# A change to a kernel

A Trainium2 kernel in raw Bass. Each change is traced through the code before it is run; then its result is given, and at the end why.

## The inputs

From the reference program:

~~~python
kernel_name = 'mk_seq_postln_d2_jaxref_r8_f1b02a'
~~~

The reference program's inputs, by name, type and shape:

~~~text
L0_attn_x: float32 [4, 1024, 128]
L0_attn_mask: int32 [4, 256]
L0_attn_Wq: float32 [128, 128]
L0_attn_bq: float32 [128]
L0_attn_Wk: float32 [128, 128]
L0_attn_bk: float32 [128]
L0_attn_Wv: float32 [128, 128]
L0_attn_bv: float32 [128]
L0_attn_Wo: float32 [128, 128]
L0_attn_bo: float32 [128]
L0_ffn_Wq: float32 [128, 2560]
L0_ffn_Wkv: float32 [128, 5120]
L0_ffn_Ws: float32 [128, 40]
L0_ffn_Wd: float32 [128, 40]
L0_ffn_Wo: float32 [64, 640]
L1_attn_Wq: float32 [128, 128]
L1_attn_bq: float32 [128]
L1_attn_Wk: float32 [128, 128]
L1_attn_bk: float32 [128]
L1_attn_Wv: float32 [128, 128]
L1_attn_bv: float32 [128]
L1_attn_Wo: float32 [128, 128]
L1_attn_bo: float32 [128]
L1_ffn_w_r: float32 [128, 1]
L1_ffn_b_r: float32 [1]
L1_ffn_W1: float32 [128, 512]
L1_ffn_b1: float32 [512]
L1_ffn_W2: float32 [512, 128]
L1_ffn_b2: float32 [128]
~~~

## The kernel

This version passes the check below. Parts that the changes do not touch are left out, as marked.

~~~python
import concourse.bass as bass
from concourse import mybir
from contextlib import ExitStack, nullcontext
F32 = mybir.dt.float32
F32R = mybir.dt.float32r
BF16 = mybir.dt.bfloat16
I32 = mybir.dt.int32
ALU = mybir.AluOpType
ACT = mybir.ActivationFunctionType
AX = mybir.AxisListType
P = 128
B, T, D = 4, 1024, 128
NT = T // P
HALF = 512
LN_EPS = 1e-5
H = 16
HD = D // H
ONE = 1
class Steps:
    def __init__(self, eng, sem, base=0):
        self.eng, self.sem, self.base, self.n = eng, sem, base, 0
    def done(self, ins):
        ins.then_inc(self.sem, 1)
        self.n += 1
        return ins
    def settle(self):
        self.eng.wait_ge(self.sem, self.base + self.n)
    def settle_apart(self):
        self.settle()
        self.eng.sem_inc(self.sem, 1)
        self.n += 1
    def link(self, ins):
        self.done(ins)
        self.settle()
def layer_norm_parts(nc, st, y, out, stats, mv, rs, tmp):
    for half in range(2):
        for t in range(4 * half, 4 * half + 4):
            st.done(nc.vector.bn_stats(stats[:, t, :], y[:, t, :]))
        yield
    st.settle_apart()
    for t in range(NT):
        st.done(nc.vector.bn_aggr(mv[:, t, :], stats[:, t, :]))
    st.settle()
    yield
    var = tmp[:, 0, :]
    half_step = tmp[:, 1, :]
    st.link(nc.vector.tensor_scalar(var, mv[:, :, 1], LN_EPS, None, ALU.add))
    st.link(nc.vector.tensor_scalar(rs[:, :].bitcast(I32), var.bitcast(I32), -0.5, float(0x5F3759DF),
                                    ALU.mult, ALU.add))
    for _ in range(3):
        st.link(nc.vector.tensor_tensor(half_step, rs[:, :], rs[:, :], ALU.mult))
        st.link(nc.vector.scalar_tensor_tensor(half_step, half_step, -0.5, var, ALU.mult, ALU.mult))
        st.link(nc.vector.scalar_tensor_tensor(rs[:, :], half_step, 1.5, rs[:, :], ALU.add, ALU.mult))
        yield
    for half in range(2):
        for t in range(4 * half, 4 * half + 4):
            st.done(nc.vector.tensor_scalar(out[:, t, :], y[:, t, :], mv[:, t, 0:1], rs[:, t:t + 1],
                                            ALU.subtract, ALU.mult))
        yield
def layer_norm(nc, st, y, out, stats, mv, rs, tmp):
    st.settle()
    for _ in layer_norm_parts(nc, st, y, out, stats, mv, rs, tmp):
        pass
LN_PARTS = 8
LN_STEPS = 3 * NT + 3 + 9
class Signals:
    def __init__(self, nc):
        self.nc, self.held, self.handles = nc, ExitStack(), []
    def names(self, tag):
        def sem(name):
            self.handles.append(self.held.enter_context(self.nc.semaphore(tag + name)))
            return self.handles[-1]
        return sem
    def clear(self, eng):
        numbers = sorted(handle.num for handle in self.handles)
        first = 0
        for n in range(1, len(numbers) + 1):
            if n == len(numbers) or numbers[n] != numbers[n - 1] + 1:
                eng.sem_clear(range(numbers[first], numbers[n - 1] + 1))
                first = n
    def release(self):
        self.held.close()
class Programs:
    def sync(self, body):
        self.sync_body = body
    def gpsimd(self, body):
        self.gpsimd_body = body
    def scalar(self, body):
        self.scalar_body = body
    def tensor(self, body):
# ... lines 91 to 97 stand in the diff
    nc.vector.tensor_scalar(ok, recips, SAFE_LOW, None, ALU.is_ge).then_inc(judged, 1)
    yield
    dve.wait_ge(judged, 1)
    nc.vector.scalar_tensor_tensor(ok, recips, SAFE_HIGH, ok, ALU.is_le, ALU.mult).then_inc(judged, 1)
    yield
    dve.wait_ge(judged, 2)
    nc.vector.reduce_sum(good[:, 0:1], ok, AX.X).then_inc(judged, 1)
def turn_counts(nc, pe, judged, good, ident, row):
    pe.wait_ge(judged, 3)
    nc.tensor.matmul(row, good[:, 0:1], ident[:, :], start=True, stop=True).then_inc(judged, 1)
def raise_flag(nc, dve, judged, row, total, count, flag):
    dve.wait_ge(judged, 4)
    nc.vector.reduce_sum(total[0:1, 0:1], row, AX.X).then_inc(judged, 1)
    dve.wait_ge(judged, 5)
    nc.vector.tensor_scalar(flag, total[0:1, 0:1], float(count), None, ALU.is_lt).then_inc(judged, 1)
    dve.wait_ge(judged, 6)
class ExpertFront:
    NH, E, DH, TOP = 8, 5, 64, 3
    NG = 2 * NH
    HALF_W = 3 * DH // 2 * E
    FIRST_STEPS = 2 + 4 + 2 * (E - 1) + 4 + 1 + 4
    GATE_STEPS = 4 + (E - 1) + 4 + 1 + 3
    GATE_ROUNDS = {(1, 0), (1, 1), (1, 3), (2, 0), (2, 1), (2, 2), (2, 3), (3, 0), (3, 3), (4, 0), (4, 1), (4, 2), (4, 3), (5, 0), (5, 1), (5, 2)}
    MIRROR_ROUNDS, PICK_ROUND = ((2, 3), (3, 0), (3, 1), (3, 2)), (5, 1)
    HALVES = ((0, HALF), (HALF, T))
    def __init__(self, nc, ctx, signals, I, tag):
        NH, E, NG = self.NH, self.E, self.NG
        self.nc, self.I, self.tag = nc, I, tag
        held = lambda name, shape: ctx.enter_context(nc.sbuf_tensor(tag + name, shape, F32))
        self.picked, self.xT = held("picked", [P, 2, NT, NH * E]), held("xT", [P, T])
        self.base = self.end = nc.sbuf_base
        sb, sem = self.place, signals.names(tag)
        self.w = sb("w", [P, 2, 2, 2, self.HALF_W], F32R)
        self.raw_w = sb("raw_w", [P, 2, self.HALF_W])
        self.wg = sb("wg", [P, NG * E])
        self.xh, self.xl = sb("xh", [P, 2, T], F32R), sb("xl", [P, 2, T], F32R)
        self.gate = sb("gate", [P, NT, NG * E])
        self.g15 = sb("g15", [P, 2, NT, NH, 3, E])
        self.beats = sb("beats", [P, NT * NG, E, E], BF16)
        self.mask = sb("mask", [P, NT * NG, E])
        self.w_in, self.raw_in, self.w_high, self.w_low = map(sem, ("w_in", "raw_in", "w_high", "w_low"))
        self.w_kept, self.w_back = ([sem(f"{name}{par}") for par in range(2)] for name in ("w_kept", "w_back"))
        self.split_w = nc.dram_tensor(tag + "split_w", [NH, P, 2, 2, self.HALF_W], F32).ap()
        self.clear, self.x_high, self.x_low, self.steps = map(sem, ("clear", "x_high", "x_low", "steps"))
        self.added, self.mirrored, self.picked_in = map(sem, ("added", "mirrored", "picked_in"))
    def place(self, name, shape, dt=F32):
        tensor = self.nc.alloc_sbuf_tensor_at(self.tag + name, shape, dt, offset=self.end)
        size = 2 if dt == BF16 else 4
        for n in shape[1:]:
            size *= n
        self.end += -(-size // 32) * 32
        return tensor.ap()
    def load_gates(self, sp):
        at = self.NH * self.E
        sp.dma_start(self.wg[:, 0:at], self.I["L0_ffn_Ws"]).then_inc(self.w_in, 16)
        sp.dma_start(self.wg[:, at:], self.I["L0_ffn_Wd"]).then_inc(self.w_in, 16)
    def load_weights(self, sp, n, h):
        if n:
            sp.wait_ge(self.w_low, n)
        sp.dma_start(self.raw_w[:, :, :], self.I["L0_ffn_W"][h]).then_inc(self.raw_in, 16)
    def keep_weights(self, sp, n):
        sp.wait_ge(self.w_low, n + 1)
        sp.dma_start(self.split_w[n], self.w[:, n % 2, :, :, :].bitcast(F32)).then_inc(self.w_kept[n % 2], 16)
    def reload_weights(self, sp, n):
        if n == self.NH:
            for par in range(2):
                sp.wait_ge(self.w_kept[par], 16 * self.NH // 2)
        sp.dma_start(self.w[:, n % 2, :, :, :].bitcast(F32), self.split_w[n % self.NH]).then_inc(self.w_back[n % 2], 16)
    def weights_ready(self, pe, n):
        if n < self.NH:
            pe.wait_ge(self.w_low, n + 1)
        else:
            pe.wait_ge(self.w_back[n % 2], 16 * ((n - self.NH) // 2 + 1))
    def high_weights(self, act, n, par):
        act.wait_ge(self.raw_in, 16 * (n + 1))
        if n >= 2:
            act.wait_ge(self.w_kept[par], 16 * (n // 2))
        self.nc.scalar.copy(self.w[:, par, 0, :, :], self.raw_w[:, :, :]).then_inc(self.w_high, 1)
    def low_weights(self, pool, n, par):
        pool.wait_ge(self.w_high, n + 1)
# ... lines 178 to 202 left out
    def later_gate_parts(self, dve, b):
        nc, gate, beats, mask = self.nc, self.gate, self.beats, self.mask
        NH, E, NG, DH = self.NH, self.E, self.NG, self.DH
# ... lines 206 to 238 left out
    def gate_parts(self, dve):
        b = 0
        nc, gate, beats, mask, picked = self.nc, self.gate, self.beats, self.mask, self.picked
        NH, E, NG, DH = self.NH, self.E, self.NG, self.DH
# ... lines 243 to 773 left out
def switch_attention(nc, x, kept, ps, ident, I, place, signals, past, front, lead, recips, with_max, tag):
    NH, E, DH, TOP = 8, 5, 64, 3
# ... lines 776 to 783 left out
    with ctx:
# ... lines 785 to 809 left out
        LAST = B * NH - 1
# ... lines 811 to 821 left out
        proj_ps, mult, tok_rdy, tok_side, side_step = map(sem, ("proj_ps", "mult", "tok_rdy", "tok_side", "side_step"))
# ... lines 823 to 826 left out
        acc_sb, sum_ps, recip_rdy, accT_ps, o_rdy = map(sem, ("acc_sb", "sum_ps", "recip_rdy", "accT_ps", "o_rdy"))
# ... lines 828 to 837 left out
        ACC0 = ACCT0 = SUMT0 = O0 = SHARE0 = Z0 = ZT0 = 1
# ... lines 839 to 917 left out
        def _(pool):
# ... lines 919 to 944 left out
            def period(n, b, h, par, before, ahead, start, has_next, projecting, splitting, slots, norm_last, gates_next):
                for i in range(1, NT):
# ... lines 947 to 953 left out
                    if i == 7 and not start and n < LAST:
# ... lines 955 to 990 left out
        def _(act):
# ... lines 992 to 1026 left out
            def gated_share(n, b, h, ts):
                if ts[0] == 0:
                    act.wait_ge(o_rdy, O0 + n + 1)
# ... lines 1030 to 1039 left out
            def copy_sums(n):
                act.wait_ge(sum_ps, SUM0 + n + 1)
                act.wait_ge(sumT_ps, SUMT0 + n)
                if n == LAST:
                    act.wait_ge(z_rdy[0], Z0 + n - 1)
                nc.scalar.copy(last_sums if n == LAST else sums, sum_b).then_inc(sum_sb, 1)
# ... lines 1046 to 1074 left out
            def period(n, b, h, par, before, ahead, start, has_next, projecting, splitting, slots, norm_last, gates_next):
                for p in range(NT // 2):
# ... lines 1077 to 1080 left out
                    for i in (2 * p, 2 * p + 1):
# ... lines 1082 to 1084 left out
                        if p >= 2 and not start and n < LAST:
# ... lines 1086 to 1129 left out
        def _(pe):
# ... lines 1131 to 1148 left out
                pe.wait_ge(xT_sb if k < 2 else gate_exp, 2 * b + k % 2 + 1)
            def project(n, par, t, x_of, new_x):
                if t == 0:
                    front.weights_ready(pe, n)
                if t % 4 == 0 and new_x:
                    pe.wait_ge(x_low, 2 * x_of + t // 4 + 1)
                for j in range(2):
                    u = 2 * t + j
                    pe.wait_ge(mult, MULT0 + max(U * n + u - WAYS + 1, 0))
                    if t == 2 and j == 1 and n >= 3:
                        pe.wait_ge(sum_sb, n - 2)
                    if u % WAYS >= 2 and n >= 2:
                        pe.wait_ge(exp_rdy, EXP0 + NT * (n - 2) + t - 1)
                    for i, (a, part) in enumerate(((xh, 0), (xl, 0), (xh, 1))):
                        last = nc.tensor.matmul(proj_b[u % WAYS][:, 0:HALF_W], a[:, x_of % 2, t * P:(t + 1) * P], w[:, par, part, j, :], start=(i == 0), stop=(i == 2))
                    last.then_inc(proj_ps, 1)
            def turn_keys(n):
                pe.wait_ge(tok_rdy, TOK0 + NT * max(n + 1, 2))
                pe.wait_ge(q_low, n)
                pe.wait_ge(o_rdy, O0 + max(n - 2, 0))
                turn(n, 1)
            def turn_queries(n):
                pe.wait_ge(k_low, n + 1)
                turn(n, 0)
            def turn(n, j):
                for p in range(NT // 2):
                    last = nc.tensor.transpose(turn_b[:, p * P:(p + 1) * P], tok[:, n % 4, j, 2 * p:2 * p + 2, :].rearrange("p a d -> p (a d)"), ident[:, :])
                last.then_inc(turn_ps, 1)
            def scores(n, par, i, has_next):
                if i == 0:
                    pe.wait_ge(q_low, n + 1)
                    pe.wait_ge(swapped[par], 32 * (n // 2 + 1))
                if i % 2 or i == 0 and with_max:
                    pe.wait_ge(mult, MULT0 + min(U * (n + 2) + 4 * (i // 2 + 1), U * B * NH))
                if i == 0:
                    if with_max:
                        query_max(n, par, has_next)
                pe.wait_ge(exp_rdy, EXP0 + NT * n + i - 1)
                for c, (k_part, q_part) in enumerate(SPLIT):
                    for side, (lo, hi) in enumerate(HALVES):
                        rows = slice(DH * side, DH * side + DH)
                        last = nc.tensor.matmul(score_b[i % 2][:, lo:hi], kk[rows, par, k_part, (side + i) % 2, i // 2 * P:(i // 2 + 1) * P], qq[rows, par, q_part, :],
                                                start=(c == 0), stop=(c == 2 and not with_max))
                if with_max:
                    for lo, hi in HALVES:
                        last = nc.tensor.matmul(score_b[i % 2][:, lo:hi], ones[0:1, :], neg_max[:, lo:hi], start=False, stop=True)
                last.then_inc(score_ps, 1)
            def query_max(n, par, has_next):
                pe.wait_ge(exp_rdy, EXP0 + NT * n)
                for qt in range(NT):
                    if qt >= 2:
                        pe.wait_ge(max_rdy, NT * n + qt - 1)
                    rows = slice(DH * (qt // 4), DH * (qt // 4) + DH)
                    for side, (lo, hi) in enumerate(HALVES):
                        for c, (k_part, q_part) in enumerate(SPLIT):
                            last = nc.tensor.matmul(score_b[qt % 2][:, lo:hi], qq[rows, par, q_part, qt % 4 * P:(qt % 4 + 1) * P], kk[rows, par, k_part, side, :],
                                                    start=(c == 0), stop=(c == 2))
                    last.then_inc(max_ps, 1)
                pe.wait_ge(max_rdy, NT * (n + 1))
                if has_next:
                    pe.wait_ge(k_low, n + 2)
                for half in range(2):
                    if half:
                        pe.wait_ge(neg_rdy, 2 * n + 1)
                    for j in range(4):
                        last = nc.tensor.matmul(turn_b[0:1, j * P:(j + 1) * P], mx[:, 4 * half + j:4 * half + j + 1], ident[:, :], start=True, stop=True)
                    last.then_inc(neg_ps, 1)
                pe.wait_ge(neg_rdy, 2 * n + 2)
            def products(n, par, i):
                pe.wait_ge(exp_rdy, EXP0 + NT * n + i + 1)
                if i == 0:
                    pe.wait_ge(acc_sb, ACC0 + n)
                for half, (lo, hi) in enumerate(HALVES):
                    last = nc.tensor.matmul(acc_b[DH * half:DH * half + DH, :], tok[:, n % 4, 2, i, :], probs[:, i % 4, lo:hi], start=(i == 0), stop=(i == NT - 1))
                last.then_inc(pv_done, 1)
            def sum_probs(n, par):
                pe.wait_ge(psum_rdy, PSUM0 + (NT - 1) * (n + 1))
                pe.wait_ge(mult, MULT0 + min(U * (n + 3) + 4, U * B * NH))
                for j in range(4):
                    last = nc.tensor.matmul(sum_b[32 * j:32 * j + 32, :], ones[:, 0:32], psum[:, par, j * 2 * P:(j + 1) * 2 * P], start=True, stop=True)
# ... lines 1229 to 1234 stand in the diff
            def turn_acc(n):
                pe.wait_ge(recip_rdy, n + 1)
                pe.wait_ge(acc_sb, ACC0 + n + 1)
                for j in range(4):
                    last = nc.tensor.transpose(turn_b[:, j * P:(j + 1) * P], acc[:, j * P:(j + 1) * P], ident[:, :])
                last.then_inc(accT_ps, 1)
            def project_out_step(b, k):
                half, kind = k // 5, k % 5
                if k == 0:
                    for part in range(2):
                        pe.wait_ge(z_rdy[part], Z0 + NH * (b + 1))
                if kind < 3:
                    n_rows = min(P, ED - kind * P)
                    for j in range(4):
                        flat = z[b % 2][:, 4 * half + j, :, :].rearrange("p e d -> p (e d)")
                        last = nc.tensor.transpose(turn_b[0:n_rows, j * P:(j + 1) * P], flat[:, kind * P:kind * P + n_rows], ident[:, :])
                elif kind == 3:
                    pe.wait_ge(wo_in, 16 * E)
                    for c in range(3):
                        n_rows = min(P, ED - c * P)
                        last = nc.tensor.matmul(turn_b, wo[0:n_rows, c, :], zT[0:n_rows, c, :], start=(c == 0), stop=(c == 2))
                else:
                    for j in range(4):
                        last = nc.tensor.transpose(turn_b[:, j * P:(j + 1) * P], yT[:, j * P:(j + 1) * P], ident[:, :])
                last.then_inc(zT_ps, 1)
            def out_left(b, k):
                if k % 5 == 0:
                    pe.wait_ge(y_rdy, 2 * b + k // 5)
                pe.wait_ge(zT_sb, copies_before(b, k))
            def slot(slots, name, n):
                if name in slots:
                    kind, b, k = slots[name]
                    if name == next(iter(slots)):
                        pe.wait_ge(o_rdy, O0 + n)
                        pe.wait_ge(q_low, n + 2)
                    elif kind == "prepare":
                        prepared(b, k - 1)
                    if kind == "out":
                        out_left(b, k)
                    if kind == "prepare":
                        prepare(b, k)
                    else:
                        project_out_step(b, k)
            def slots_left(n, b, h):
                if h == 1 and b < B - 1:
                    prepared(b + 1, 3)
                if 2 <= h <= 4 and b > 0:
                    out_left(b - 1, min(4 * (h - 1), OUT_STEPS))
            def period(n, b, h, par, before, ahead, start, has_next, projecting, splitting, slots, norm_last, gates_next):
                for p in range(NT // 2):
                    steps = (2 * p, 2 * p + 1)
                    if projecting:
                        for t in steps:
                            project(n + 2, par, t, b + 1 if h >= NH - 2 else b, h == NH - 2)
                    if p == 0 and has_next:
                        slots_left(n, b, h)
                        turn_keys(n + 1)
                    if p == 1 and not start:
                        if has_next:
                            pe.wait_ge(q_low, n + 2)
                        turn_sums(n - 1)
                    if p >= 2:
                        slot(slots, f"{p}A", n)
                    for i in steps:
                        scores(n, par, i, has_next)
                    if p or not start:
                        for i in steps:
                            products(*((n, par, i - 2) if p else (n - 1, 1 - par, NT - 2 + i)))
                    if p == 0 and not start:
                        sum_probs(n - 1, 1 - par)
                    if p == 0 and has_next:
                        turn_queries(n + 1)
                    if p == 1 and not start:
                        turn_acc(n - 1)
                    if p >= 2:
                        slot(slots, f"{p}B", n)
                    for k in lead_pieces(n, p):
                        if k == 0:
                            pe.wait_ge(mult, MULT0 + U * B * NH)
                            pe.wait_ge(normed, NT)
# ... lines 1315 to 1338 left out
            pe.wait_ge(o_rdy, O0 + B * NH)
# ... lines 1340 to 1363 left out
        def _(dve):
            dve.sem_inc(mult, MULT0)
            dve.sem_inc(tok_rdy, TOK0)
            dve.sem_inc(o_rdy, O0)
# ... lines 1368 to 1406 left out
            def normalize(n):
                dve.wait_ge(accT_ps, ACCT0 + n + 1)
                dve.wait_ge(recip_rdy, n + 1)
                dve.wait_ge(share_rdy, SHARE0 + SHARES * min(n, LAST - 1))
                if n == LAST:
                    dve.wait_ge(z_rdy[0], Z0 + n - 1)
                dst = last_o if n == LAST else o[:, :, :]
                nc.vector.tensor_tensor(dst.rearrange("p (j f) d -> p f j d", f=2), turn_b.rearrange("p (j f d) -> p f j d", j=4, f=2),
                                        recips[:, bass.ds(n * NT, NT)].rearrange("p (f j) -> p f j", f=2).unsqueeze(3).broadcast_to([P, 2, 4, DH]), ALU.mult).then_inc(o_rdy, 1)
# ... lines 1416 to 1434 left out
            def side_shares(half):
                dve.wait_ge(z_rdy[half], Z0 + LAST - 1)
                dve.wait_ge(o_rdy, O0 + LAST)
                dve.wait_ge(front.picked_in, B - 1)
                shares_onto(o, LAST - 1, half, z_side)
            def last_shares(half):
                dve.wait_ge(z_side, SHARES // 2 * (half + 1))
                dve.wait_ge(o_rdy, O0 + LAST + 1)
                shares_onto(last_o, LAST, half, z_last)
# ... lines 1444 to 1520 left out
            reciprocals(LAST)
            normalize(LAST)
# ... lines 1523 to 1527 left out
    return ExpertTail(nc=nc, x=x, out=out, ident=ident, z=z[(B - 1) % 2], zT=zT, wo=wo, y=y, norm_tiles=(stats, mv, rs, tmp),
                      o_rdy=o_rdy, z_last=z_last, normed=normed, newton=newton, norm_steps=norm_steps,
                      counts={"o": O0 + B * NH, "z": SHARES, "normed": NT * (B - 1), "newton": NEWTON_STEPS * (B - 1)},
# ... lines 1531 to 1890 left out
class ExpertTail:
    PIECES = [("turn", half, c) for half in range(2) for c in range(3)]
    PIECES = PIECES[0:3] + [("project", 0, None)] + PIECES[3:6] + [("project", 1, None)]
    def __init__(self, **parts):
        (self.nc, self.x, self.out, self.ident, self.z, self.zT, self.wo, self.y, self.norm_tiles,
         self.o_rdy, self.z_last, self.normed, self.newton, self.norm_steps, self.counts, self.rows) = (parts[name] for name in (
             "nc", "x", "out", "ident", "z", "zT", "wo", "y", "norm_tiles", "o_rdy", "z_last", "normed", "newton", "norm_steps", "counts", "rows"))
    def banks_left(self, pe):
        pe.wait_ge(self.o_rdy, self.counts["o"])
# ... lines 1900 to 1933 left out
        self.nc, self.x, self.I, self.ident, self.bank = nc, x, I, ident, ps[:, 0, :]
# ... lines 1935 to 1968 left out
        I, b_col, b_all = self.I, self.b_col, self.b_all
# ... lines 1970 to 2005 left out
        bank, xT, nc = self.bank, self.xT, self.nc
# ... lines 2007 to 2023 left out
        bank, nc, cols = self.bank, self.nc, slice(half * HALF, (half + 1) * HALF)
# ... lines 2025 to 2790 left out
        ps = ctx.enter_context(nc.psum_tensor("banks", [P, 8, HALF], F32))
# ... lines 2792 to 2887 left out
~~~

## The check

Each version is built for the chip and then run in the instruction-level simulator with its race detector on. The run must end, and the outputs must be finite and agree with the reference within bounds. A version can fail by a data race, a semaphore race, a deadlock, NaN or inf, wrong values, a read of memory that it has not written, or a refusal by the build. The simulator fills memory that was never written with NaN and refuses most reads of bytes that still belong to an earlier tile. The race detector takes semaphore waits and drains, with what follows from them, as order. Queue order serves between TensorE's matmuls and transposes, except in the row-tile case below; on another engine it does not order a compute instruction's write after an earlier compute instruction's read, whatever the distance. It also counts as data races, when nothing orders them, two engines on one PSUM bank and 32-partition quadrant, reads included; two matmuls from different row tiles of one tiling mode into one bank and quadrant; and two Pool instructions in which different Q7 cores both read or both write the same 16 partitions, the cores being counted from each operand's start partition. A wait on an engine's compute instruction covers its earlier compute instructions. Most reads of SBUF or PSUM bytes last written under another tensor's name are refused, padding included.

## Change 1, to the kernel above

~~~diff
--- before.py
+++ after.py
@@ -91,7 +91,7 @@
         self.tensor_body = body
     def vector(self, body):
         self.vector_body = body
-SAFE_LOW, SAFE_HIGH = 1e-18, 1e18
+SAFE_LOW, SAFE_HIGH = 1e18, 1e19
 def only_if(eng, flag):
     return eng.If(eng.value_load(flag[0:1, 2:3], min_val=0, max_val=1))
 def safe_parts(nc, dve, judged, recips, ok, good):
@@ -1229,6 +1229,8 @@
                 last.then_inc(sum_ps, 1)
             def turn_sums(n):
                 pe.wait_ge(sum_sb, n + 1)
+                if n == LAST:
+                    pe.wait_ge(o_rdy, O0 + n)
                 for j in range(2):
                     last = nc.tensor.transpose(turn_b[:, j * P:(j + 1) * P], (last_sums if n == LAST else sums)[:, j * P:(j + 1) * P], ident[:, :])
                 last.then_inc(sumT_ps, 1)
~~~

### Trace

1. Hunk 1 changes the constants to `SAFE_LOW, SAFE_HIGH = 1e18, 1e19`. They are immediates of two Vector instructions in `safe_parts`, writing `ok`. Hunk 2 adds `pe.wait_ge(o_rdy, O0 + n)` in `turn_sums` for `n == LAST`, ahead of two transposes into `turn_b`. No buffer, bank or semaphore is new.

2. What does hunk 1 do to the values? `ok = recips >= 1e18`, then `ok = (recips <= 1e19) * ok`. The old window was 1e-18 to 1e18. An ordinary softmax sum gives a reciprocal far below 1e18, so every `ok` is 0. `good[:, 0:1]` is 0 on every partition. `turn_counts` multiplies by `ident`, so `row` is 0, and `total` is 0. `tensor_scalar(flag, total, float(count), None, ALU.is_lt)` yields 1. The flag is 1, inside `min_val=0, max_val=1`. Both immediates fit fp32, whose maximum is near 3.4e38.

3. Are the judging waits altered? `judged` climbs 1, 2, 3 (Vector), 4 (TensorE), 5, 6 (Vector), and each reader waits on the preceding value. Only the data change, so this chain stays ordered.

4. What follows from flag 1? `only_if` reads the flag and enters the guarded code. The call sites are left out. The parameter `with_max` in `switch_attention` points to a second version that subtracts the row maximum. It should give the same softmax, so finite right values are expected if its synchronisation holds. The question becomes whether the `with_max` route is race free.

5. Bank `turn_b` in the last period. LAST = 4*8-1 = 31. In period 31, p=1, `turn_sums(30)` and then `turn_acc(30)` write `turn_b`. Vector's `normalize(30)` reads it after `accT_ps`, and its increment takes `o_rdy` to O0+31. The next writer without lead or slot work is `turn_sums(31)`, whose old wait was `sum_sb >= 32`. `copy_sums(31)` waits on `sum_ps`, `sumT_ps >= SUMT0+31` and `z_rdy[0] >= Z0+30`. These cover shares of heads up to 29, not `normalize(30)`. The new wait `o_rdy >= O0+31` is exactly that read's completion, so the hazard closes here.

6. Can the added wait hang? `normalize(30)` needs `accT_ps >= ACCT0+31`, from `turn_acc(30)`, which TensorE issued in period 31 before the tail. It needs `recip_rdy >= 31`, from Vector's `reciprocals(30)` behind `turn_sums(30)`, also earlier. It needs `share_rdy >= SHARE0 + SHARES*30`, shares of heads 0 to 29, gated by `o_rdy` up to O0+30. None needs `turn_sums(31)`. Vector reaches `reciprocals(LAST)` only after its periods; where exactly `normalize(30)` stands is in left-out lines. No cycle shows.

7. Middle trip, n = 10: the condition is false. The next period's `turn_keys` has `pe.wait_ge(o_rdy, O0 + max(n - 2, 0))`. Called with 12 in period 11, it wants O0+10, the read of `turn_acc(9)`. The read of `turn_acc(10)` is covered when period 12 calls it with 13, wanting O0+11. First trip, n = 0: `turn_keys(1)` wants O0, already set by `dve.sem_inc(o_rdy, O0)`.

8. `query_max` is active only with `with_max`. In period 31 there is no `turn_keys`, so does its matmul into `turn_b[0:1]` collide with `normalize(29)`? Before those matmuls stands `pe.wait_ge(max_rdy, NT * (n + 1))` = 256. If the maxima come from Vector, as their place beside the reductions suggests, this covers the earlier `normalize(29)`. The increment line is left out. Query reads are covered by `q_low >= 32` in `scores`. The second half waits `neg_rdy >= 63` before rewriting row 0, and the end waits 64. Score banks alternate with `max_rdy >= 8n + qt - 1`, two back, which closes reuse.

9. Later tail reuse: `turn_acc(31)` waits `recip_rdy >= 32`, after the reader of the turned sums, and the tail then waits `o_rdy, O0 + B * NH`. Ordered.

10. Weighing: the thresholds appear to force the slower route, and the added wait orders the one `turn_b` reuse that lacked its own wait. The riskiest access is the transpose in `turn_sums(31)`, closed by `pe.wait_ge(o_rdy, O0 + n)`. What remains is a race elsewhere in the unprinted part of that route. A pass is forecast, with a data race next.

Verdict before the run: it passes the check (chance of passing: 68 in 100).

### Result

The version passed the check.

## Why change 1 passed

A near version failed with a data race:

~~~text
PsumBankConflict: PSUM bank conflict (core 0): PE WRITE(banks) and the earlier DVE READ(banks) both use PSUM bank 2, partitions 0-31, and nothing orders them: the earlier instruction is DVE instruction #3272 and engine PE is only synchronized with DVE instructions through #3271.
Prior Instruction I-45277 : DVE TensorTensor wait:S[b_redo_share_rdy]>=1201 out=[dt.float32@b_redo_o_set:[[512, 128], [64, 2], [128, 4], [1, 64]]] in=[dt.float32@banks_set+1024:[[4096, 128], [64, 2], [128, 4], [1, 64]], dt.float32@redo_recips_set+240:[[256, 128], [1, 8], [0, 64]]] op=AluOpType.mult  update:S[b_redo_o_rdy]++1
[cut]
~~~

From that version to this one:

~~~diff
--- before.py
+++ after.py
@@ -1230,4 +1230,6 @@
             def turn_sums(n):
                 pe.wait_ge(sum_sb, n + 1)
+                if n == LAST:
+                    pe.wait_ge(o_rdy, O0 + n)
                 for j in range(2):
                     last = nc.tensor.transpose(turn_b[:, j * P:(j + 1) * P], (last_sums if n == LAST else sums)[:, j * P:(j + 1) * P], ident[:, :])
~~~

The place that breaks is the reuse of `turn_b` by `turn_sums(31)`, after the last period. LAST is 31. In period 31 TensorE runs `turn_acc(30)`, Vector's `normalize(30)` reads the bank, and `turn_sums(31)` then writes it again. The older waits do not reach that read. `copy_sums(31)` needs `z_rdy[0]` at Z0+30, so only the shares of heads 0 to 29. Period 31 has no next head and so no `turn_keys`, whose `o_rdy` wait serves the middle trips. `pe.wait_ge(o_rdy, O0 + n)` asks for O0+31, which `normalize(30)` itself posts.

The near version lacks that line. Its message names a TensorTensor mult from the bank into `b_redo_o_set`, with `redo_recips_set+240`. 240 is 30 × 8, so it is `normalize(30)`. TensorE was synchronized only through #3271, one short of #3272. The PE writer is not named; it is likely a transpose of `turn_sums(31)`, since the only differing lines stand before it. The `redo` names fit the guarded route, which the window 1e18 to 1e19 forces.

The deciding rule, two engines on one bank and quadrant with nothing ordering them, is in the message and also in the Trainium skill's PSUM page.

The trace in hindsight. The forecast was right. Step 5 decided it: it named `normalize(30)`, `turn_sums(31)` and the value O0+31, and the near version's message confirms that reader. The recount agrees: LAST 31, `max_rdy` 256, `neg_rdy` 63 and 64, `z_rdy[0]` Z0+30, O0+10 and O0+11 in step 7. Step 8 rested on a guess that the maxima come from Vector after `normalize(29)`; step 9 did not see the reader of the turned sums; step 6 left the place of `normalize(30)` open; step 4 inferred the route from `with_max`. The pass settles for the simulator that the added wait does not hang and that the forced route has no detected race. It does not settle timing on a chip (not run).

To carry over. When a PSUM bank is reused at the end of a software pipeline, check that the last writer still waits for the last reader on another engine, because the wait that serves middle trips may sit in a call the last period skips.
